# A change to a kernel

A Trainium2 kernel in raw Bass. Each change is traced through the code before it is run; then its result is given, and at the end why.

## The inputs

From the reference program:

~~~python
kernel_name = 'mk_gnn_resnorm_d1_gnn_r32_c59dbb'
_drawn_inputs = setup_inputs
def setup_inputs(seed: int=0):
    np.random.seed(seed)
    _w = jnp.asarray
    def _rec_inputs():
        import jax
        import jax.numpy as jnp
        _gk = jax.random.key(seed)
        x = -0.0003713 + 1 * jax.random.normal(jax.random.fold_in(_gk, 1), (3125, 256), jnp.float32)
        src = jax.random.randint(jax.random.fold_in(_gk, 2), (50000,), 0, 3125, jnp.int32)
        dst = jax.random.randint(jax.random.fold_in(_gk, 3), (50000,), 0, 3125, jnp.int32)
        _o = jnp.argsort(dst, stable=True)
        src = src[_o]
        dst = dst[_o]
        edge_type_8 = jax.random.randint(jax.random.fold_in(_gk, 12), (50000,), 0, 8, jnp.int32)
        return (x, src, dst, edge_type_8)
    x, src, dst, edge_type_8 = _rec_inputs()
    def _L0_gnn_setup():
        import jax, jax.numpy as jnp
        import numpy as np
        N, E = (50000, 25000)
        IN = HID = OUT = 256
        K = 3
        def _gcn_norm(edge_index, num_nodes):
            row, col = (edge_index[0], edge_index[1])
            deg = jax.ops.segment_sum(jnp.ones((edge_index.shape[1],), jnp.float32), col, num_segments=num_nodes)
            dis = jnp.where(deg > 0, jax.lax.rsqrt(jnp.maximum(deg, 1.0)), 0.0)
            return dis[row] * dis[col]
        def _tagconv(x, src, dst, norm, W, b):
            out = x @ W[0]
            h = x
            for k in range(1, K + 1):
                msg = norm[:, None] * h[src]
                h = jax.ops.segment_sum(msg, dst, num_segments=x.shape[0])
                out = out + h @ W[k]
            return out + b
        key = jax.random.key(seed)
        ks = jax.random.split(key, 9)
        s = 0.02
        return {'x': jax.random.normal(ks[0], (N, IN), dtype=jnp.float32), 'edge_index': jax.random.randint(ks[1], (2, E), 0, N, dtype=jnp.int32), 'edge_type': jax.random.randint(ks[2], (E,), 0, 8, dtype=jnp.int32), 'W1': jax.random.normal(ks[3], (K + 1, IN, HID), dtype=jnp.float32) * s, 'b1': jnp.zeros((HID,), dtype=jnp.float32), 'W2': jax.random.normal(ks[4], (K + 1, HID, HID), dtype=jnp.float32) * s, 'b2': jnp.zeros((HID,), dtype=jnp.float32), 'W3': jax.random.normal(ks[5], (K + 1, HID, OUT), dtype=jnp.float32) * s, 'b3': jnp.zeros((OUT,), dtype=jnp.float32)}
    _L0_gnn_all = _L0_gnn_setup()
    _L0_gnn_in = {k: v for k, v in _L0_gnn_all.items() if k in ('W1', 'b1', 'W2', 'b2', 'W3', 'b3')}
    del _L0_gnn_all
    return {'x': x, 'src': src, 'dst': dst, 'edge_type_8': edge_type_8, 'L0_gnn_W1': _L0_gnn_in['W1'], 'L0_gnn_b1': _L0_gnn_in['b1'], 'L0_gnn_W2': _L0_gnn_in['W2'], 'L0_gnn_b2': _L0_gnn_in['b2'], 'L0_gnn_W3': _L0_gnn_in['W3'], 'L0_gnn_b3': _L0_gnn_in['b3']}
def setup_inputs(seed=0):
    import zlib
    import numpy as np
    out = dict(_drawn_inputs(seed))
    spreads = {'L0_gnn_b1': (0.0, 0.544), 'L0_gnn_b2': (0.0, 0.1), 'L0_gnn_b3': (0.0, 0.1)}
    factors = {'L0_gnn_W1': 3.608}
    for name, (base, spread) in spreads.items():
        noise = np.random.default_rng([zlib.crc32(name.encode()), seed]).standard_normal(out[name].shape)
        drawn = base * np.exp(spread * noise) if base else spread * noise
        out[name] = jnp.asarray(drawn.astype(out[name].dtype))
    for name, factor in factors.items():
        out[name] = (out[name] * factor).astype(out[name].dtype)
    return out
~~~

## The kernel

This version passes the check below. Parts that the changes do not touch are left out, as marked.

~~~python
from contextlib import ExitStack
import concourse.bass as bass
from concourse import mybir
P = 128
N = 3125
E = 50000
F = 256
NT = 25
NP = NT * P
TAIL = N - (NT - 1) * P
EVEN = TAIL // 16 * 16
WIN = 128
GRAN = 16
GD = 5
GS = 4
GW = GS * GD
TD = 19
ND = TD * P
DENSE = [*range(TD), NT - 1]
TAILAT = (NT - 1) * P
BH = GS * -(-ND // GW)
BT = TAILAT // GD
NTB = -(-N // GD) - BT
NW = BH + NTB
NG = -(-NW // GS)
NC = BH * GD
TC = TAILAT - BT * GD
NQ = 3
QW = 5
QK = -(-BH // P)
HALF = 64
GH = 32
GV = 5
PG = 2
PW = PG * GV
PF = PW - 1
NPAIR = -(-(N - ND) // (PG * GH))
NE = NPAIR * PW
NR = NE + NTB
NHOP = 2 * (NT - 1 - TD)
NGA = NHOP * PF
NST = GV * (NT - TD)
LONG = ((0, 2), (0, 0), (1, 0))
WG = WIN // GRAN
FULL = (GV - 1) * WG
NSLOT, NFIRST = 24, 16
SGW = 18
FIRST = {3: 2, 5: 5, 6: 7, 8: 10, 9: 15, 11: 17, 12: 20, 14: 22, 15: 25, 16: 27, 18: 30}
STEPS = {4: 5, 8: 10, 11: 15, 15: 20, 19: 25}
JZ = 1536
HP = 125
HN = N // HP
HV = HN + 1
KQ = 2
QB = 2 * QW + 1
MID = (GD - 1) / 2
VALID = MID * MID + 0.5
KEYS = NT * GD
BV = 8
# ... lines 60 to 68 stand in the diff
LATER = (0, 2, 5, 9, 10, 15)
AHEAD = 9
BEHIND_P = {6: (4, 5), 7: (6,)}
KEYED = {("V", 0, 3, 5): 0, ("V", 0, 3, 15): 1}
BEHIND_V = {3: (0, 1), 5: (2, 3), 6: (4, 5), 7: (6,), 19: (7,), 21: (8,), 23: (9,), 24: (10,)}
SECOND = 11
MARKS = {("V", 0, 3, 1): 3, ("V", 0, 3, 3): 5, ("V", 0, 3, 5): 7, ("V", 0, 3, 9): 9, ("V", 0, 3, 18): 11, ("V", 0, 3, 22): 13}
SPLITS = {("V", 0, 3, 8): 3, ("V", 0, 3, 11): 4, ("V", 0, 3, 14): 5}
PAIRED = (6, 6, 2, 2)
MID_D, MID_G, LEAD = 8, 14, 16
NW1 = 6
AQ = (0, 1, 2)
VL = 2
RB = 4
SC = 64.0
# ... lines 84 to 106 left out
def sequence(L, k):
    most, last = [*range(NST - GV)], [*range(NST - GV, NST)]
    if (L, k) == (0, 2):
        return most[:2 * GV] + last + most[2 * GV:]
    return last + most if (L, k) in LONG else most
def schedule():
    out = [("P", 0, 3, t) for t in range(NT)]
    for L in range(3):
        for k in (2, 1, 0):
            done, at, turned, fresh = [], 0, 0, []
            steps = FIRST if (L, k) == (0, 2) else LONGER if (L, k) in LONG else LAST if (L, k) == (2, 0) else STEPS
            for i, t in enumerate(dense(L, k)):
                if L == 0:
# ... lines 120 to 123 left out
                    out += [("S", 0, k, tile_of(st)) for st in sequence(L, k)[at:steps.get(i, at)] if st % GV == 0]
# ... lines 125 to 131 left out
                for s in sequence(L, k)[at:steps.get(i, at)]:
                    out.append(("G", L, k, s))
# ... lines 134 to 143 left out
def tile_of(s):
    return TD + s // GV
def last_step(s):
    return s % GV == GV - 1
def window(g, v):
    return g * GV + (v if g % PG == 0 else (v + 1) % GV)
def fetches(s):
    v, g = s % GV, P // GH * (s // GV)
    q = P // GH if tile_of(s) < NT - 1 else PG
    d = PF * (g // PG) + q * v
    if v < GV - 1:
        return [(d + j, window(g + j, v)) for j in range(q)]
    return [(d + j, window(g + PG * j, v)) for j in range(q // PG)]
def multiplied(s):
    v, g = s % GV, P // GH * (s // GV)
    q = P // GH if tile_of(s) < NT - 1 else PG
# ... lines 160 to 164 left out
    before = hops[:hops.index((L, k))]
    return NGA * len(before) + PF * sum(hop in LONG for hop in before)
def ring(sched):
    slots, use, before = list(range(NFIRST)), {}, {}
    out = {}
    for L, k, s in (it[1:] for it in sched if it[0] == "G"):
# ... lines 171 to 179 left out
def general_path(nc, x, edges, Ws, bb, vd, out, A8, bank, cst, dg, w, g, lnb, identf, onesf, S, s_msg):
# ... lines 181 to 204 left out
    def opened(e):
        e.sem_inc(S["s_ld"], 1)
# ... lines 207 to 210 left out
    op("pool", lambda e: e.iota(iot, pattern=[[1, PT * P]], base=0, channel_multiplier=0,
# ... lines 212 to 221 left out
    def deg_dve(e, i, n0):
        e.wait_ge(S["s_ld"], i + n0 + 1)
        e.tensor_scalar(oh[:, 0:P], iot[:, 0:P], dlo[:, bass.ds(i, 1)], None, ALU.is_equal)
        e.tensor_scalar(oh[:, P:P + NT], iot[:, 0:NT], dhi[:, bass.ds(i, 1)], None,
                        ALU.is_equal).then_inc(S["s_lp"], 1)
    def deg_pe(e, i, n0):
        e.wait_ge(S["s_lp"], i + n0 + 1)
        e.matmul(DG[:, 0:NT], oh[:, 0:P], oh[:, P:P + NT], start=False, stop=False,
                 skip_group_check=True).then_inc(S["s_ld"], 1)
    loop({"dve": deg_dve, "pe": deg_pe}, 0)
    op("dve", lambda e: e.tensor_copy(dg[:, 0, :], DG[:, 0:NT]))
    op("dve", lambda e: e.tensor_scalar(dg[:, 1, :], dg[:, 0, :], 1.0, None, ALU.max))
    op("act", lambda e: e.activation(dg[:, 2, :], dg[:, 1, :], ACT.Sqrt))
    op("dve", lambda e: e.reciprocal(dg[:, 3, :], dg[:, 1, :]))
    op("dve", lambda e: e.tensor_scalar(dg[:, 4, :], dg[:, 0, :], 1.0, None, ALU.min))
    op("dve", lambda e: e.tensor_tensor(cst[:, 0, :], dg[:, 3, :], dg[:, 4, :], ALU.mult))
    op("dve", lambda e: e.reciprocal(dg[:, 5, :], dg[:, 2, :]))
    op("dve", lambda e: e.tensor_tensor(dg[:, 6, :], dg[:, 5, :], dg[:, 1, :], ALU.mult))
    op("dve", lambda e: e.tensor_tensor(dg[:, 7, :], dg[:, 6, :], dg[:, 2, :], ALU.add))
    op("dve", lambda e: e.tensor_scalar(cst[:, 2, :], dg[:, 7, :], 0.5, None, ALU.mult))
    op("dve", lambda e: e.reciprocal(cst[:, 3, :], cst[:, 2, :]))
# ... lines 243 to 254 left out
    def v_out(t, acc, b):
        op("dve", lambda e: e.tensor_scalar(wt, acc, cst[:, 0, t:t + 1], None, ALU.mult))
# ... lines 257 to 262 left out
    for L in range(3):
# ... lines 264 to 270 left out
        for k in (2, 1, 0):
            for q in range(NQ):
# ... lines 273 to 278 left out
                def hop_dve(e, i, n0, q=q):
                    e.wait_ge(S["s_ld"], i + n0 + 1)
# ... lines 281 to 285 left out
                def hop_pool(e, i, n0, ms=s_msg[loops[0] - 1], src=vd[(k + 1) % 2 if k < 2 else 1]):
                    e.wait_ge(S["s_lp"], 2 * i + n0 + n0 - NCH + 1)
                    e.sem_inc(S["s_pl"], 1)
                    e.indirect_dma_start(msg, None, src[:, :],
                                         bass.IndirectOffsetOnAxis(ap=smi[:, 0:1], axis=0)).then_inc(ms, 16)
                def hop_pe(e, i, n0, ms=s_msg[loops[0] - 1], tiles=tiles, accs=accs):
# ... lines 292 to 296 left out
                    mm.then_inc(S["s_ld"], 1)
# ... lines 298 to 326 left out
    def run(eng, name):
        turn = 0
        for n, (who, fn, inc) in enumerate(line):
# ... lines 330 to 334 left out
            if who == "loop":
                if name in fn:
# ... lines 337 to 339 left out
                    if name == "pe":
                        eng.wait_ge(S["s_ld"], (inc + 1) * NCH + 1)
# ... lines 342 to 361 left out
def trailing(sched, empty, split):
# ... lines 363 to 366 left out
    def ends():
        return [("V",) + it[1:] for it in waiting]
    for it in sched:
        if it[0] == "G":
# ... lines 371 to 381 left out
        if (L, k) == (0, 2):
            if t in dense(L, k):
# ... lines 384 to 388 left out
                out += gs[:empty] + waiting + gs[empty:split] + ends() + gs[split:] + [("A", DENSE.index(t))]
# ... lines 390 to 400 left out
        held = ("V",) + it[1:] if k > 0 else None
# ... lines 402 to 405 left out
def bass_tag_gnn_layernorm(nc, x, xt, table, heads, edges, Ws, bs, vd, vh, out):
# ... lines 407 to 411 left out
    for it in SCHED:
# ... lines 413 to 418 left out
        elif it[0] == "G":
            if not last_step(it[3]):
                steps += 1
                free_of[it[1:]] = ("s_gm", steps)
# ... lines 423 to 430 left out
    for L, k in HOPS:
        for st in range(NST if (L, k) in LONG else NST - GV):
# ... lines 433 to 436 left out
    with ExitStack() as ctx:
# ... lines 438 to 445 left out
        V = [sb(f"V{i}", [P, NT, 512], F16) for i in range(2)]
        SG = sb("SG", [P, NE, GH], F8)
        KS = sb("KS", [P, NR], I32)
        KD = sb("KD", [P, NR], F16)
        found = sb("found", [4 * NPAIR, 1], F32)
        less = sb("less", [4 * NPAIR, 1], F32)
        per = sb("per", [NR, 8], F32)
        mid = sb("mid", [NR, 2], F32)
        tk = sb("tk", [P, 5, NTB], F32)
        GB = sb("GB", [P, NSLOT, 512], F16)
# ... lines 456 to 462 left out
        thS = sb("thS", [P, GD + 1], F32)
        cS = sb("cS", [P, len(AQ), GD + 1], F32)
        cD = sb("cD", [P, len(AQ), GD], F32)
        dgw = sb("dgw", [P, QW, GD], F32)
        dgh = sb("dgh", [P, QW, GD], F16)
        thr = sb("thr", [P, 2, QW], F32)
        idx = sb("idx", [P, 8], I32)
        dg = sb("dg", [P, 8, NT], F32)
        cst = sb("cst", [P, 8, NT], F32)
# ... lines 472 to 479 left out
        onesf = sb("onesf", [P, 2], F32)
        v1 = V[1][:, :, :].rearrange("p a b -> p (a b)")
# ... lines 482 to 490 left out
        v0 = V[0][:, :, :].rearrange("p a b -> p (a b)")
# ... lines 492 to 496 left out
        OG = v0[0:HP, 8704:8704 + HV * 4 * NPAIR].rearrange("p (u j v) -> p u j v", u=U2, v=VL)
        iotaQ = gb[:, 0:QB * VL].rearrange("p (j v) -> p j v", v=VL)
        iotaG = gb[:, 64:64 + 4 * NPAIR * VL].rearrange("p (j v) -> p j v", v=VL)
        rules = gb[0:1, 2048:2048 + 16 * NR].bitcast(F32).rearrange("p (d r) -> p d r", r=NR)
        ruled = gb[0:8, 5632:5632 + 2 * NR].bitcast(F32)
        place = gb[0:NR, 4096:4096 + 2 * P].bitcast(F32)
        mine = gb[0:4 * NPAIR, 4608:4608 + 8 * NR].bitcast(F32).rearrange("p (j r) -> p j r", r=NR)
        places = gb[:, 1344:1344 + GD * P + GD - 1]
        m_low, m_from, m_past = (gb[0:HALF, 512 + P * i:512 + P * (i + 1)] for i in range(3))
        G = g1[:, 8960:8960 + 4 * P * (QW + 1)].bitcast(I32).rearrange("p (q s e) -> p q s e", q=QW + 1, s=2)
        wf, tf = (z[:, :, :].rearrange("p a b -> p (a b)") for z in (w, t1))
        gf = v0[:, 10240:10240 + 2 * P * QW].bitcast(F32)
# ... lines 509 to 526 left out
            if before:
                user[e] = before[-1]
        last_init = max(e for e in range(NT) if bank_of[e] > 4)
        PB = [bank[bank_of[e]] for e in range(len(p_of))]
        def first_acc(t):
            at = F * (t % 2) if t < len(PAIRED) else 0
            return bank[bank_of[pe_no[(0, 3, t)]]][0:P if t < NT - 1 else HALF, at:at + F]
        def x_part(c, half):
            a, b = XC[c], XC[c + 1]
            return (gT[:, a:b, :, half, :], xT[:, F * a:F * b].rearrange("p (t c n) -> p t c n", c=2, n=P))
        TB = bank[3:5]
        CB = bank[3]
        BB = bank[5:7]
# ... lines 540 to 546 stand in the diff
        s_xt = [sem(f"s_xt{i}") for i in range(2)]
        s_x = [sem(f"s_x{i}") for i in range(len(XC) - 1)]
        s_ol = [sem(f"s_ol{i}") for i in range(RB)]
        s_msg = [sem(f"s_msg{i}") for i in range(9 * NQ)]
        s_gl = [sem(f"s_gl{i}") for i in range(QW + 1)]
        s_vd = [sem(f"s_vd{i}") for i in range(2)]
        s_gb = [sem(f"s_gb{i}") for i in range(NSLOT)]
        split = [w[:, i, :].bitcast(F16).rearrange("p (c h m) -> p c h m", c=2, h=2) for i in range(2)]
        def landings(L, t):
            return 16 * len([key for key, i in x_no.items()
                             if i <= x_no[(L, t)] and n_of[(key[0] - 1, 0, key[1])] % 2 == n_of[(L - 1, 0, t)] % 2])
        block = ctx.enter_context(nc.Block())
        general = general_path(nc, x, edges, Ws, bb, vd, out, A8, bank, cst, dg, w, g, lnb, identf, onesf, S, s_msg)
# ... lines 560 to 576 left out
        def _(sp):
# ... lines 578 to 580 left out
            def keep(L, k, n):
# ... lines 582 to 584 left out
                if t < NT - 1:
                    sp.dma_start(vh[b][t * P:t * P + P, :], V[b][:, t, :]).then_inc(s_vd[b], 16)
                    return
                sp.dma_start(vh[b][t * P:t * P + HALF, 0:F], V[b][0:HALF, t, 0:F]).then_inc(s_vd[b], 16)
                sp.dma_start(vh[b][t * P:t * P + HALF, F:512], V[b][HALF:P, t, 0:F]).then_inc(s_vd[b], 16)
            def flip(L, t):
                if by_queue(L, t):
                    n = n_of[(L - 1, 0, t)]
                    sp.wait_ge(S["s_yl"], x_no[(L, t)] + 1)
                    sp.dma_start_transpose(gT[:, t].rearrange("p c h m -> p (c h) m"),
                                           split[n % 2].rearrange("p c h m -> p (c h m)")).then_inc(s_xt[n % 2], 16)
# ... lines 596 to 621 left out
            sp.wait_ge(S["s_pc"], SPREAD)
            sp.dma_start(ruled, rules).then_inc(S["s_rl"], 16)
# ... lines 624 to 662 left out
        def _(pool):
            iota = dict(channel_multiplier=0, allow_small_or_imprecise_dtypes=True)
            pool.memset(ones16[:, :], 1.0).then_inc(S["s_cst"], 1)
            pool.iota(iotaB, pattern=[[1, P], [0, VL]], base=0, **iota).then_inc(S["s_cst"], 1)
            pool.iota(iotaQ, pattern=[[1, QB], [0, VL]], base=0, **iota).then_inc(S["s_cst"], 1)
            pool.memset(gb[0:HALF, 512:512 + 3 * P], 1.0).then_inc(S["s_cst"], 1)
            pool.wait_ge(S["s_cst"], 4)
            pool.affine_select(out=m_low, in_=m_low, compare_op=ALU.is_gt, fill=0.0, base=0,
                               pattern=[[1, P]], channel_multiplier=-1).then_inc(S["s_cst"], 1)
            pool.affine_select(out=m_from, in_=m_from, compare_op=ALU.is_ge, fill=0.0, base=0,
                               pattern=[[-1, P]], channel_multiplier=1).then_inc(S["s_cst"], 1)
            pool.affine_select(out=m_past, in_=m_past, compare_op=ALU.is_gt, fill=0.0, base=-HALF,
                               pattern=[[1, P]], channel_multiplier=-1).then_inc(S["s_cst"], 1)
            pool.wait_ge(S["s_cst"], 5)
            pool.affine_select(out=m_low, in_=m_low, compare_op=ALU.is_ge, fill=0.0, base=HALF,
                               pattern=[[-1, P]], channel_multiplier=1).then_inc(S["s_cst"], 1)
            for j, (step, first) in enumerate(((PG * GH, ND), (PG * GH, ND + PG * GH), (PG * GH, ND + GH),
                                               (GD, BT * GD))):
                pool.iota(iotaG[:, NPAIR * j:NPAIR * (j + 1), :], pattern=[[step, NPAIR], [0, VL]], base=first - JZ,
                          **iota).then_inc(S["s_cst"], 1)
            pool.iota(thr[:, 0, :], pattern=[[GD * P, QW]], base=0, channel_multiplier=GD,
                      allow_small_or_imprecise_dtypes=True).then_inc(S["s_cst"], 1)
            pool.memset(identf[:, :], 0.0).then_inc(S["s_cst"], 1)
            pool.wait_ge(S["s_cst"], 14)
            pool.tensor_scalar(thr[:, 1, :], thr[:, 0, :], MID, 0.0, ALU.add, ALU.add).then_inc(S["s_cst"], 1)
# ... lines 688 to 693 stand in the diff
                               pattern=[[0, 1]], channel_multiplier=-1).then_inc(S["s_pc"], 1)
# ... lines 695 to 705 stand in the diff
            pool.wait_ge(S["s_pl5"], 1)
            pool.affine_select(out=places, in_=places, compare_op=ALU.not_equal, fill=1.0, base=GD - 1,
                               pattern=[[-1, GD * P + GD - 1]], channel_multiplier=GD).then_inc(S["s_pl5"], 1)
# ... lines 709 to 722 stand in the diff
            picked(to[:, 0], 0, NPAIR, PW)
            picked(to[:, 1], 2, NPAIR, PW)
            picked(to[:, 2, :, 0:GV - 1], 0, NPAIR, GV - 1)
            picked(to[:, 2, :, GV + 1:PW], 1, NPAIR, GV - 1)
# ... lines 727 to 732 stand in the diff
            steps5 = 0
            def done5(ins):
                nonlocal steps5
                steps5 += 1
                ins.then_inc(S["s_ps5"], 1)
                pool.wait_ge(S["s_ps5"], steps5)
            def factors():
                pool.wait_ge(S["s_dg"], 4)
                pool.wait_ge(S["s_c0"], 1)
                pool.tensor_scalar(cst[:, 1, :], cst[:, 0, :], SC, 0.0, ALU.mult, ALU.add).then_inc(S["s_cs"], 1)
                pool.tensor_scalar(cst[:, 7, :], dg[:, 7, :], 0.5 / SX, 0.0, ALU.mult, ALU.add).then_inc(S["s_sm"], 1)
                pool.tensor_scalar(cst[:, 3, :], dg[:, 5, :], 2.0 / SV, 0.0, ALU.mult, ALU.add).then_inc(S["s_cs"], 1)
                pool.tensor_scalar(cst[:, 4, :], dg[:, 5, :], 2.0 / (SV * SC), 0.0, ALU.mult,
# ... lines 746 to 767 stand in the diff
            def enlarged(t):
                r = P if t < NT - 1 else HALF
                pool.wait_ge(S["s_a2"], t + 1)
                if t >= RB:
# ... lines 772 to 780 stand in the diff
            factors()
            for t in range(RB, 6):
                enlarged(t)
# ... lines 784 to 790 stand in the diff
            for t in range(12, NT):
                enlarged(t)
            pool.wait_ge(S["s_s5"], 2)
            for h, (L, k) in enumerate(HOPS):
                pool.wait_ge(s_vd[vbuf[(L, k + 1)]], 16 * (NT + 1) * (h // 2 + 1))
                was = None
                for st in (it[3] for it in SCHED if it[:3] == ("G", L, k)):
                    for d, p in fetches(st):
                        slot, _, before = RING[fetched(L, k) + d]
                        if before not in (None, was):
                            name, count = free_of[before]
                            pool.wait_ge(S[name], count)
                        was = before
                        pool.indirect_dma_start(GB[:, slot, :], None, vh[vbuf[(L, k + 1)]][:, :],
                                                bass.IndirectOffsetOnAxis(ap=KS[:, p:p + 1], axis=0))\
# ... lines 806 to 808 left out
        def _(act):
            act.wait_ge(S["s_cst"], 1)
            act.activation(lnb[:, 0, 0:1], ones16[:, 0:1], ACT.Sign)
            act.wait_ge(S["s_w"], 16)
            act.activation(Whl[:, 0, :, 3, 0:F], W3, ACT.Copy, scale=SW).then_inc(S["s_whi"], 1)
            def x_high(c):
# ... lines 815 to 817 left out
                if XC[c + 1] > 21:
                    act.wait_ge(S["s_k5"], 2)
                high, xs = x_part(c, 0)
                act.activation(high, xs, ACT.Copy, scale=SX).then_inc(S["s_xh"], 1)
            def w_high(u, high, scratch):
                act.wait_ge(s_xl[u % RB], 16 * (u // RB + 1))
                act.activation(high, xr[:, u % RB, :], ACT.Copy, scale=SV).then_inc(S["s_wi"], 1)
# ... lines 825 to 827 left out
                act.activation(scratch, high, ACT.Copy, scale=SC).then_inc(S["s_wi"], 1)
            def scale_start(k, t):
                act.wait_ge(S["s_pj"], s_no[(0, k, t)] + 1)
                acc = PB[pe_no[(0, k, t)]][:, 0:512 if t < NT - 1 else F]
                act.activation(acc, acc, ACT.Copy, scale=cst[:, 7, t:t + 1]).then_inc(S["s_pm"], 1)
# ... lines 833 to 836 left out
            act.wait_ge(S["s_cst"], 17)
            for q in AQ:
                act.wait_ge(S["s_dl"], q + 1)
                for i in range(GD + 1):
                    n = (q * (GD + 1) + i) * P
                    act.activation(v0[:, n:n + P], gf[:, q * P:(q + 1) * P], ACT.Sign, scale=2.0,
                                   bias=thS[:, i:i + 1], accum_out=cS[:, q, i:i + 1]).then_inc(S["s_sg"], 1)
            act.wait_ge(S["s_cst"], 18)
            act.activation(lnb[:, 1, 0:2], onesf[:, :], ACT.Sqrt)
            act.wait_ge(S["s_gc"], 1)
            act.wait_ge(S["s_pc"], 3)
            act.activation(found[:, :], bank[5][0:4 * NPAIR, 0:1], ACT.Relu, bias=less[:, :]).then_inc(S["s_cp5"], 1)
            act.wait_ge(S["s_dg"], 1)
            act.activation(dg[:, 2, :], dg[:, 1, :], ACT.Sqrt).then_inc(S["s_sq"], 1)
# ... lines 851 to 854 left out
            def columns(gi):
# ... lines 856 to 858 left out
                to = z[:, :, at:at + n * GD]
                act.activation(to.rearrange("p a (g w) -> p a g w", w=GD),
                               BB[gi % 2][:, 0:n * KEYS].rearrange("p (g a w) -> p a g w", a=NT, w=GD),
                               ACT.Copy, saturate=False).then_inc(S["s_ev"], 1)
            def last_rows(i):
                act.wait_ge(S["s_ev"], groups_of(i)[-1] + 1)
                if i == TD:
                    act.wait_ge(S["s_at0"], 1)
                    act.activation(AT[HALF:P, NT - 1, :], AT[0:HALF, NT - 1, :], ACT.Copy,
                                   scale=1.0 / SC).then_inc(S["s_at"], 1)
                    return
                act.activation(A8[HALF:P, NT - 1, i * P:(i + 1) * P], A8[0:HALF, NT - 1, i * P:(i + 1) * P], ACT.Copy,
                               scale=1.0 / SC, saturate=False).then_inc(S["s_at"], 1)
            def scaled(ms):
                act.wait_ge(S["s_nr"], turn(ms[0]) + 1)
                for m in ms:
# ... lines 875 to 882 stand in the diff
                if KEYED.get(was) == 1:
                    kept(1)
                if was and was[:3] == ("V", 0, 3):
                    for gi in BEHIND_V.get(was[3], ()):
                        columns(gi)
                        if gi == groups_of(0)[-1]:
                            last_rows(0)
                if was == ("V", 0, 3, 3):
                    act.wait_ge(S["s_cs"], 4)
                    act.wait_ge(S["s_sm"], 1)
                    act.activation(cst[HALF:P, 7, NT - 1:NT], cst[0:HALF, 7, NT - 1:NT], ACT.Copy).then_inc(S["s_sm"], 1)
                    act.activation(cst[HALF:P, 4, NT - 1:NT], cst[0:HALF, 4, NT - 1:NT], ACT.Copy).then_inc(S["s_sm"], 1)
                if was in SPLITS:
                    x_high(SPLITS[was])
                if was == ("V", 0, 3, 7):
                    act.wait_ge(S["s_sm"], 2)
                    scale_start(2, 0)
                was = it
# ... lines 901 to 911 left out
                if it[0] == "T":
# ... lines 913 to 917 left out
                    act.activation(gT[:, t, :, 0, :], TB[j % 2][:, 0:F].rearrange("p (c m) -> p c m", c=2),
                                   ACT.Copy, scale=1.0 / SC).then_inc(S["s_th"], 1)
# ... lines 920 to 922 left out
                if (L, k) == (0, 3):
                    if what == "V":
# ... lines 925 to 927 left out
                        act.activation(V[0][0:r, t, 0:F], first_acc(t), ACT.Copy,
                                       scale=cst[0:r, 5, t:t + 1]).then_inc(S["s_a2"], 1)
                    continue
                if what == "V":
# ... lines 932 to 934 left out
                    act.activation(V[vbuf[(L, k)]][0:r, t, 0:F], PB[e][0:r, 0:F], ACT.Copy,
                                   scale=1.0 / SC).then_inc(S["s_a2"], 1)
# ... lines 937 to 940 left out
                    if k == 1 and L < 2 and n < 8:
                        act.wait_ge(S["s_vis"], NG)
                        act.wait_ge(S["s_s5"], 2 + -(-NE // SGW))
# ... lines 944 to 958 left out
                if k > 0:
                    sc = cst[0:r, 0, t:t + 1]
                elif L < 2:
                    sc = 1.0 / SV
                else:
                    sc = cst[0:r, 4, t:t + 1]
                act.activation(t1[0:r, e % RB, :], lo, ACT.Copy, scale=sc).then_inc(S["s_a1"], 1)
                if k == 0 and by_queue(L + 1, t) and L < 2:
                    n = n_of[(L, k, t)]
                    act.wait_ge(S["s_yg"], x_no[(L + 1, t)] + 1)
                    act.activation(split[n % 2][:, :, 0, :], g[:, n % 2, :].rearrange("p (c m) -> p c m", c=2),
                                   ACT.Copy, scale=1.0 / SC).then_inc(S["s_yh"], 1)
# ... lines 971 to 984 left out
        def _(pe):
            def emptied(was):
                if was[1] > 0:
                    pe.wait_ge(S["s_v"], v_no[was] + 1)
                else:
                    pe.wait_ge(S["s_d1"], pe_no[was] - NT + 1)
# ... lines 991 to 1005 left out
            pe.wait_ge(S["s_cst"], 1)
# ... lines 1007 to 1011 left out
            pe.wait_ge(S["s_cst"], 8)
            pe.wait_ge(S["s_up"], 1)
            for n, (m, a) in enumerate(((m_low, 1), (m_from, 0), (m_past, 2))):
                mm = pe.matmul(bank[7][:, 0:QW], m, upto[:, a:a + 2 * QW - 1:2], start=(n == 0), stop=(n == 2),
# ... lines 1016 to 1018 left out
            for i in range(HN):
                mm = pe.matmul(bank[5][0:4 * NPAIR, 0:1], OG[:, i // VL, :, i % VL], ones16[0:HP, 0:1], start=(i == 0),
# ... lines 1021 to 1037 left out
            pe.wait_ge(S["s_wl"], 1)
# ... lines 1039 to 1042 left out
            for b in range(GD):
                for i in range(GD):
                    at = P * b - i + GD - 1
                    mm = pe.matmul(bank[7][:, b:b + GD * (QW - 1) + 1:GD], places[:, at:at + P], dgh[:, :, i],
                                   start=(b == 0 and i == 0), stop=(i == GD - 1), skip_group_check=True)
            mm.then_inc(S["s_deg"], 1)
            def selected():
                pe.wait_ge(S["s_rl"], 16)
                pe.wait_ge(S["s_dg"], 2)
                pe.matmul(bank[7][0:NR, 0:8], ruled, identf[0:8, 0:8], start=True, stop=False, skip_group_check=True)
                pe.wait_ge(S["s_pc"], RULED)
                pe.wait_ge(S["s_cp5"], 1)
                for j in range(4):
                    mm = pe.matmul(bank[7][0:NR, 4 + j:5 + j], mine[:, j, :], found[:, :], start=False, stop=(j == 3),
# ... lines 1057 to 1068 left out
            pe.wait_ge(S["s_cst"], 16)
# ... lines 1070 to 1073 left out
            def turned():
                pe.wait_ge(S["s_k5"], 2)
# ... lines 1076 to 1079 left out
                mm.then_inc(S["s_t5"], 1)
# ... lines 1081 to 1099 left out
            def started(k, t):
# ... lines 1101 to 1104 left out
                if t == 0:
                    pe.wait_ge(S["s_cp5"], 2)
# ... lines 1107 to 1120 left out
            def gather(L, k, st):
# ... lines 1122 to 1132 left out
                for j, (d, p) in enumerate(multiplied(st)):
                    if (L, k) == (0, 2):
                        pe.wait_ge(S["s_s5"], 3 + p // SGW)
# ... lines 1136 to 1145 left out
                mm.then_inc(S["s_ps" if last_step(st) else "s_gm"], 1)
            def work(it, within={}):
# ... lines 1148 to 1153 left out
                if it[0] == "T":
# ... lines 1155 to 1161 left out
                    elif j == 1:
                        pe.wait_ge(S["s_s5"], 2)
# ... lines 1164 to 1198 left out
                if k < 3 and t == NT - 1:
                    src = V[vbuf[(L, k + 1)]]
                    if (L, k) == (0, 1):
                        pe.wait_ge(S["s_at"], len(DENSE))
# ... lines 1203 to 1211 left out
                elif k < 3:
                    src = V[vbuf[(L, k + 1)]]
# ... lines 1214 to 1216 left out
                    for n, a in enumerate(order[(L, k + 1)] if t == 0 else range(NT)):
# ... lines 1218 to 1230 left out
                        if (L, k) == (0, 2):
                            pe.wait_ge(S["s_at"], t + 1)
# ... lines 1233 to 1236 left out
            def reckon(L, k, t):
# ... lines 1238 to 1240 left out
                if (L, k, n_of[(L, k, t)]) == (2, 0, 19):
                    pe.wait_ge(S["s_ck"], 2)
                    pe.matmul(CB[0:1, 128:130], onesf[:, 0:1], chk[:, 34:36], start=True, stop=True)
                    pe.matmul(CB[0:1, 130:131], onesf[0:17, 0:1], chk[0:17, 21:22], start=True, stop=True)
                    pe.matmul(CB[0:1, 131:132], onesf[:, 0:1], chk[:, 22:23], start=True,
                              stop=True).then_inc(S["s_pk"], 1)
            within, starts, hop_over = {}, [], False
            for it in SCHED:
# ... lines 1249 to 1255 left out
                elif it[0] == "S":
                    place = MID_G if starts else LEAD if it[1:] == (0, 2, DENSE[1]) else MID_D
                    starts.append(it)
                    within.setdefault(place, []).append(it)
# ... lines 1260 to 1271 left out
        def _(dve):
            kk = 0
            def link(ins):
                nonlocal kk
                kk += 1
                ins.then_inc(S["s_wk"], 1)
# ... lines 1278 to 1288 left out
            dve.tensor_scalar(hs, hI, float(-JZ), 0.0, ALU.add, ALU.add).then_inc(S["s_hs"], 1)
            dve.wait_ge(S["s_cst"], 3)
# ... lines 1291 to 1303 left out
            dve.tensor_scalar(idx[:, 0:QW], bank[7][:, 0:QW], -1.0, 0.0, ALU.add, ALU.max).then_inc(S["s_idx"], 1)
            dve.wait_ge(S["s_cst"], 12)
            dve.wait_ge(S["s_hs"], 6)
            dve.tensor_tensor(OG, marks(iotaG, 0, U2, 4 * NPAIR), headed(hs, 0, U2, 4 * NPAIR),
                              ALU.is_gt).then_inc(S["s_og"], 1)
            dve.wait_ge(S["s_whi"], 1)
            dve.scalar_tensor_tensor(Whl[:, 0, :, 3, F:512], W3, SW, Whl[:, 0, :, 3, 0:F], ALU.mult,
                                     ALU.subtract).then_inc(S["s_wl"], 1)
            def x_low(c):
                dve.wait_ge(S["s_xh"], c + 1)
                (high, xs), (low, _) = x_part(c, 0), x_part(c, 1)
                dve.scalar_tensor_tensor(low, xs, SX, high, ALU.mult, ALU.subtract).then_inc(S["s_xd"], 1)
            def w_low(u, low, scratch):
                dve.wait_ge(S["s_wi"], 2 * u + 2)
                dve.scalar_tensor_tensor(low, xr[:, u % RB, :], SV * SC, scratch, ALU.mult,
                                         ALU.subtract).then_inc(S["s_wq"], 1)
            for c in range(2):
                x_low(c)
            def distance(q):
                dve.wait_ge(s_gl[q], 16)
                dve.tensor_tensor(gf[:, q * P:(q + 1) * P], G[:, q, 1, :], thr[:, 1, q:q + 1].broadcast_to([P, P]),
                                  ALU.subtract).then_inc(S["s_dl"], 1)
                dve.wait_ge(S["s_dl"], q + 1)
            def degrees(q):
                for i in range(GD):
                    at = 3072 + (GD * (q - len(AQ)) + i) * P
# ... lines 1330 to 1332 left out
            def keyed(c, half):
# ... lines 1334 to 1336 left out
                s_ = G[:, KQ * c:KQ * (c + 1), 0, :]
# ... lines 1338 to 1345 left out
                link(dve.scalar_tensor_tensor(kf, ai, float(GD), dl, ALU.mult, ALU.add))
# ... lines 1347 to 1352 left out
            dve.wait_ge(S["s_cst"], 15)
# ... lines 1354 to 1359 left out
            for q in range(len(AQ), QW):
# ... lines 1361 to 1364 left out
            dve.wait_ge(S["s_sg"], len(AQ) * (GD + 1))
            link(dve.tensor_tensor(cD[:, :, :], cS[:, :, 0:GD], cS[:, :, 1:GD + 1], ALU.subtract))
            dve.tensor_scalar(dgw[:, 0:len(AQ), :], cD[:, :, :], 0.5, None, ALU.mult).then_inc(S["s_dw"], 1)
            dve.wait_ge(S["s_dw"], 2)
            dve.tensor_copy(dgh[:, :, :], dgw[:, :, :]).then_inc(S["s_dw"], 1)
            x_low(2)
            nd = 0
            def dl_(ins):
                nonlocal nd
                nd += 1
                ins.then_inc(S["s_dd"], 1)
                dve.wait_ge(S["s_dd"], nd)
            dve.wait_ge(S["s_deg"], 1)
            dve.tensor_scalar(dg[:, 1, :], bank[7][:, 0:NT], 1.0, None, ALU.max).then_inc(S["s_dg"], 1)
# ... lines 1379 to 1384 stand in the diff
            dl_(dve.tensor_tensor(dg[:, 6, :], dg[:, 5, :], dg[:, 1, :], ALU.mult))
            dl_(dve.tensor_tensor(dg[:, 7, :], dg[:, 6, :], dg[:, 2, :], ALU.add))
            dve.wait_ge(S["s_c0"], 1)
            dve.scalar_tensor_tensor(cst[:, 5, :], dg[:, 7, :], 0.5 * SV / (SX * SW), cst[:, 0, :], ALU.mult,
                                     ALU.mult).then_inc(S["s_c5"], 1)
            dve.scalar_tensor_tensor(cst[:, 6, :], dg[:, 7, :], 0.5 * SV * SC / (SX * SW), cst[:, 0, :], ALU.mult,
                                     ALU.mult).then_inc(S["s_c5"], 1)
            dve.tensor_scalar(cst[:, 2, :], dg[:, 7, :], 0.5 * SC, None, ALU.mult).then_inc(S["s_cs"], 1)
            dve.reciprocal(dg[:, 5, :], dg[:, 7, :]).then_inc(S["s_dg"], 1)
            nb = 0
            def onehots(gi):
                nonlocal nb
                while nb < NB and BV * nb <= GS * (gi + 1) - 1:
# ... lines 1398 to 1411 left out
            def chosen(c):
                p0, p1 = SGW * c, min(SGW * c + SGW, NE)
                if c == 0:
                    dve.wait_ge(S["s_s5"], 2)
                dve.tensor_tensor(SG[:, p0:p1, :], iotaB[:, 0:GH, 0].unsqueeze(1).broadcast_to([P, p1 - p0, GH]),
                                  KD[:, p0:p1].unsqueeze(2).broadcast_to([P, p1 - p0, GH]),
                                  ALU.is_equal, saturate=False).then_inc(S["s_s5"], 1)
            dve.wait_ge(S["s_b"], 48)
            nst = nam = 0
            def largest(col, ap, axis):
                nonlocal nst
                dve.tensor_reduce(stat[:, col:col + 1], ap, axis, ALU.max,
# ... lines 1424 to 1435 left out
            def verdict_maxima():
# ... lines 1437 to 1443 left out
                dl_(dve.tensor_reduce(chk[:, 34:35], dg[:, 0, :], AX.X, ALU.add))
                n = NE
                kd, inside = KD[:, 0:n], t1[:, 0, 0:n]
                dl_(dve.tensor_scalar(inside, kd, 0.0, None, ALU.is_ge))
                dl_(dve.scalar_tensor_tensor(t1[:, 0, P:P + n], kd, float(GH), inside, ALU.is_lt, ALU.mult))
                dl_(dve.tensor_reduce(chk[:, 32:33], t1[:, 0, P:P + n], AX.X, ALU.add))
                dl_(dve.tensor_reduce(chk[:, 33:34], dg[:, 0, 0:TD], AX.X, ALU.add))
# ... lines 1451 to 1460 left out
            def turned():
                dve.wait_ge(S["s_t5"], 1)
                dve.tensor_copy(KS[:, :], TB[1][:, 0:NR]).then_inc(S["s_s5"], 1)
                dve.tensor_copy(KD[:, :], TB[1][:, P:P + NR]).then_inc(S["s_s5"], 1)
            def tail_keys():
                s_, d_ = KS[:, NE:NR], KD[:, NE:NR]
                ai, bi = tk[:, 0, :].bitcast(I32), tk[:, 1, :].bitcast(I32)
                dl, sq, kf = tk[:, 2, :], tk[:, 3, :], tk[:, 4, :]
                dve.wait_ge(S["s_s5"], 2)
# ... lines 1470 to 1473 left out
                link(dve.tensor_scalar(dl, d_, -MID, -float(HALF), ALU.add, ALU.max))
                link(dve.tensor_copy(KBb[:, BH:NW], bi))
                link(dve.tensor_tensor(sq, dl, dl, ALU.mult))
                link(dve.scalar_tensor_tensor(kf, ai, float(GD), dl, ALU.mult, ALU.add))
                link(dve.scalar_tensor_tensor(dl, sq, VALID, kf, ALU.max, ALU.add))
                link(dve.tensor_scalar(KKb[:, BH:NW], dl, MID - VALID, None, ALU.add))
            was = None
            for it in trailing([it for it in SCHED if it[0] != "S"], 4, 6):
                if was == ("V", 0, 3, 3):
                    dve.wait_ge(S["s_cs"], 4)
                if was in MARKS:
                    onehots(MARKS[was])
                if was in SPLITS:
                    x_low(SPLITS[was])
                if was in KEYED:
                    if KEYED[was] == 0:
# ... lines 1490 to 1493 left out
                if was == ("V", 0, 3, NT - 3):
                    turned()
                was = it
# ... lines 1497 to 1499 left out
                if it[0] == "A":
                    if SGW * it[1] < NE:
# ... lines 1502 to 1518 left out
                if (L, k) == (0, 3):
                    if what == "V":
                        r = P if t < NT - 1 else HALF
                        lo = V[0][:, t, F:512] if t < NT - 1 else V[0][HALF:P, t, 0:F]
# ... lines 1523 to 1525 left out
                        dve.scalar_tensor_tensor(lo, first_acc(t), cst[0:r, 6, t:t + 1], t1[0:r, t % RB, :], ALU.mult,
                                                 ALU.subtract).then_inc(S["s_v"], 1)
# ... lines 1528 to 1533 left out
                if k > 0:
                    v = v_no[(L, k, t)]
                    vb = V[vbuf[(L, k)]]
                if what == "V":
# ... lines 1538 to 1548 left out
                    if (L, k) == (0, 1):
                        largest(9 * NT + t, gT[:, t, :, 0, :], AX.XY)
                        largest(v_no[(0, 2, t)], V[vbuf[(0, 2)]][:, t, 0:F], AX.X)
# ... lines 1552 to 1566 left out
                if k > 0:
# ... lines 1568 to 1570 left out
                    dve.scalar_tensor_tensor(hi, hi, cst[0:r, 1, t:t + 1], lt, ALU.mult,
                                             ALU.add).then_inc(S["s_d1"], 1)
                elif L < 2:
# ... lines 1574 to 1582 left out
                    if by_queue(L + 1, t):
                        dve.tensor_scalar(g[0:r, n % 2, :], we, 0.0, None, ALU.max).then_inc(S["s_yg"], 1)
                        dve.wait_ge(S["s_yh"], x_no[(L + 1, t)] + 1)
                        dve.scalar_tensor_tensor(split[n % 2][:, :, 1, :], split[n % 2][:, :, 0, :], -SC,
                                                 g[:, n % 2, :].rearrange("p (c m) -> p c m", c=2),
                                                 ALU.mult, ALU.add).then_inc(S["s_yl"], 1)
# ... lines 1589 to 1594 left out
                else:
# ... lines 1596 to 1640 left out
                    dve.scalar_tensor_tensor(lg[:, :, 10:11], lg[:, :, 6:7], -1.0, lg[:, :, 9:10], ALU.mult,
                                             ALU.mult).then_inc(S["s_nr"], 1)
# ... lines 1643 to 1675 left out
~~~

## The check

Each version is built for the chip and then run in the instruction-level simulator with its race detector on. The run must end, and the outputs must be finite and agree with the reference within bounds. A version can fail by a data race, a semaphore race, a deadlock, NaN or inf, wrong values, a read of memory that it has not written, or a refusal by the build. The simulator fills memory that was never written with NaN and refuses most reads of bytes that still belong to an earlier tile.

## Change 1, to the kernel above

~~~diff
--- before.py
+++ after.py
@@ -60,9 +60,10 @@
 NB = -(-NW // BV)
 NO = 3
 CST = 22
-SPREAD = 17
-RULED = 24
+SPREAD = 19
+RULED = 29
 OUTSIDE = 4096.0
+NEVER = -1048576.0
 LONGER = {2: 5, 5: 10, 8: 15, 12: 20, 15: 25, 18: 30}
 LAST = {4: 5, 8: 10, 11: 15, 15: 20, 18: 25}
 LAG = 3
@@ -540,7 +541,7 @@
         names = ("s_h s_w s_b s_cst s_cnt s_idx s_wk s_ki s_kt s_kb s_ka s_hs s_oh s_up s_og s_gc s_vis s_ev "
                  "s_ob s_dw s_pl5 s_rl s_wq s_wi s_deg s_dg s_sq s_cs s_whi s_xh s_xd s_pj s_pm s_sm s_c0 s_c5 s_hs64 s_ps s_a1 s_d1 s_a2 "
                  "s_v s_g s_tp s_th s_tl s_z s_ln s_sd s_o s_dd s_st s_ck s_pk s_flag s_turn s_lp "
-                 "s_ld s_pl s_at s_at0 s_sg s_dl s_pc s_yg s_yh s_yl s_ps5 s_cp5 s_k5 s_t5 s_s5 s_gm s_nr s_wl").split()
+                 "s_ld s_pl s_at s_at0 s_sg s_dl s_pc s_yg s_yh s_yl s_ps5 s_cp5 s_k5 s_t5 s_s5 s_gm s_nr s_ix s_mi s_pd s_wl").split()
         S = {n: sem(n) for n in names}
         t2 = w[:, 2:4, :]
         s_xl = [sem(f"s_xl{i}") for i in range(RB)]
@@ -688,6 +689,11 @@
             pool.affine_select(out=identf[:, :], in_=identf[:, :], compare_op=ALU.not_equal, fill=1.0, base=0,
                                pattern=[[-1, P]], channel_multiplier=1).then_inc(S["s_cst"], 1)
             pool.iota(thS[:, :], pattern=[[-2, GD + 1]], base=GD, **iota).then_inc(S["s_cst"], 1)
+            pool.memset(onesf[:, :], 1.0).then_inc(S["s_cst"], 1)
+            pool.wait_ge(S["s_idx"], 1)
+            for q in range(QW):
+                pool.indirect_dma_start(G[:, q, :, :].rearrange("p s e -> p (s e)"), None, table[:, :],
+                                        bass.IndirectOffsetOnAxis(ap=idx[:, q:q + 1], axis=0)).then_inc(s_gl[q], 16)
             pool.memset(less[:, :], -1.0).then_inc(S["s_pc"], 1)
             pool.wait_ge(S["s_pc"], 1)
             pool.affine_select(out=less[:, :], in_=less[:, :], compare_op=ALU.is_ge, fill=-float(FULL), base=NPAIR - 1,
@@ -695,11 +701,6 @@
             pool.wait_ge(S["s_pc"], 2)
             pool.affine_select(out=less[:, :], in_=less[:, :], compare_op=ALU.is_ge, fill=-1.0, base=2 * NPAIR - 1,
                                pattern=[[0, 1]], channel_multiplier=-1).then_inc(S["s_pc"], 1)
-            pool.memset(onesf[:, :], 1.0).then_inc(S["s_cst"], 1)
-            pool.wait_ge(S["s_idx"], 1)
-            for q in range(QW):
-                pool.indirect_dma_start(G[:, q, :, :].rearrange("p s e -> p (s e)"), None, table[:, :],
-                                        bass.IndirectOffsetOnAxis(ap=idx[:, q:q + 1], axis=0)).then_inc(s_gl[q], 16)
             pool.memset(mine, 0.0).then_inc(S["s_pc"], 1)
             pool.memset(rules, 0.0).then_inc(S["s_pc"], 1)
             pool.memset(places, 0.0).then_inc(S["s_pl5"], 1)
@@ -709,14 +710,17 @@
             by = rules[:, :, 0:NE].rearrange("p d (u m) -> p d u m", m=PW)
             to = mine[:, :, 0:NE].rearrange("p j (u m) -> p j u m", m=PW)
             pool.wait_ge(S["s_pc"], 5)
-            for d, a, b in ((0, 1, 1), (1, GRAN, -GRAN), (2, 1, -1), (7, -GRAN * FULL, -1)):
+            for d, a, b in ((1, -GRAN, GRAN), (2, 1, -1), (7, -GRAN * FULL, -1)):
                 pool.memset(by[:, d, :, GV - 1], float(a)).then_inc(S["s_pc"], 1)
                 pool.memset(by[:, d, :, GV], float(b)).then_inc(S["s_pc"], 1)
+            pool.memset(by[:, 5, :, GV - 1:GV + 1], -float(FULL)).then_inc(S["s_pc"], 1)
+            for z in (by[:, 5, :, 0:GV - 1], by[:, 5, :, GV + 1:PW], rules[:, 5, NE:NR]):
+                pool.memset(z, NEVER).then_inc(S["s_pc"], 1)
             pool.iota(by[:, 6, :, 0:GV - 1], pattern=[[0, NPAIR], [WG, GV - 1]], base=0, **iota).then_inc(S["s_pc"], 1)
             pool.iota(by[:, 6, :, GV + 1:PW], pattern=[[0, NPAIR], [WG, GV - 1]], base=0, **iota).then_inc(S["s_pc"], 1)
-            pool.iota(rules[:, 3, 0:NE].rearrange("p (g v) -> p g v", v=GV), pattern=[[GH, NE // GV], [0, GV]],
-                      base=ND, **iota).then_inc(S["s_pc"], 1)
-            pool.iota(rules[:, 3, NE:NR], pattern=[[GD, NTB]], base=BT * GD, **iota).then_inc(S["s_pc"], 1)
+            pool.iota(rules[:, 3, 0:NE].rearrange("p (g v) -> p g v", v=GV), pattern=[[-GH, NE // GV], [0, GV]],
+                      base=-ND - int(OUTSIDE), **iota).then_inc(S["s_pc"], 1)
+            pool.iota(rules[:, 3, NE:NR], pattern=[[-GD, NTB]], base=-BT * GD - int(OUTSIDE), **iota).then_inc(S["s_pc"], 1)
             def picked(z, j, n, width, value=1.0):
                 pool.affine_select(out=z, in_=z, compare_op=ALU.not_equal, fill=value, base=-NPAIR * j,
                                    pattern=[[-1, n], [0, width]], channel_multiplier=1).then_inc(S["s_pc"], 1)
@@ -727,6 +731,9 @@
             picked(mine[:, 2, NE:NR].unsqueeze(2), 3, NTB, 1)
             picked(to[:, 3, :, GV - 1:GV], 0, NPAIR, 1, -float(GRAN))
             picked(to[:, 3, :, GV:GV + 1], 1, NPAIR, 1, float(GRAN))
+            picked(to[:, 2, :, GV - 1:GV + 1], 2, NPAIR, 2)
+            picked(to[:, 3, :, GV - 1:GV], 2, NPAIR, 1, float(GRAN))
+            picked(to[:, 3, :, GV:GV + 1], 2, NPAIR, 1, -float(GRAN))
             pool.iota(place, pattern=[[1, P]], base=0, **iota).then_inc(S["s_pc"], 1)
             for n, many in enumerate((float(E), 0.0, 17.0, float(E))):
                 pool.memset(want[:, n:n + 1], many).then_inc(S["s_cst"], 1)
@@ -746,22 +753,14 @@
                                    ALU.add).then_inc(S["s_cs"], 1)
                 pool.memset(AT[:, :, TC + TAIL:TC + HALF], 0.0).then_inc(S["s_at0"], 1)
             def fetch_edges():
-                pool.wait_ge(S["s_cp5"], 2)
-                done5(pool.tensor_scalar(mid[:, 0:1], per[:, 4:5], float(FULL), per[:, 5:6], ALU.add, ALU.min))
-                done5(pool.tensor_scalar(idx[0:NR, QW:QW + 1], mid[:, 0:1], per[:, 0:1], per[:, 6:7], ALU.mult,
-                                         ALU.add))
+                pool.wait_ge(S["s_ix"], 1)
                 pool.indirect_dma_start(G[0:NR, QW, :, :].rearrange("p s e -> p (s e)"), None, table[:, :],
                                         bass.IndirectOffsetOnAxis(ap=idx[0:NR, QW:QW + 1], axis=0))\
                     .then_inc(s_gl[QW], 16)
-            def place_edges():
-                pool.wait_ge(S["s_pc"], RULED + 1)
-                done5(pool.tensor_scalar(mid[:, 1:2], mid[:, 0:1], per[:, 1:2], per[:, 7:8], ALU.mult, ALU.add))
-                done5(pool.tensor_scalar(place, place, per[:, 2:3], mid[:, 1:2], ALU.mult, ALU.add))
-                done5(pool.tensor_scalar(place, place, -1.0, 0.0, ALU.max, ALU.min))
-                done5(pool.tensor_scalar(place, place, OUTSIDE, per[:, 3:4], ALU.mult, ALU.subtract))
             def pass_edges():
                 pool.wait_ge(S["s_ki"], 1)
                 pool.wait_ge(s_gl[QW], 16)
+                pool.wait_ge(S["s_pd"], 4)
                 pool.tensor_copy(wf[0:NR, 0:P], G[0:NR, QW, 0, :]).then_inc(S["s_k5"], 1)
                 done5(pool.tensor_copy(wf[0:NR, P:2 * P], G[0:NR, QW, 1, :]))
                 pool.tensor_tensor(wf[0:NR, P:2 * P], wf[0:NR, P:2 * P], place, ALU.add).then_inc(S["s_k5"], 1)
@@ -772,9 +771,6 @@
                     pool.wait_ge(S["s_v"], t - RB + 1)
                 pool.tensor_scalar(t1[0:r, t % RB, :], V[0][0:r, t, 0:F], SC, 0.0, ALU.mult,
                                    ALU.add).then_inc(S["s_hs64"], 1)
-            pool.wait_ge(S["s_dg"], 3)
-            done5(pool.tensor_scalar(dg[:, 4, :], dg[:, 0, :], 1.0, 0.0, ALU.min, ALU.add))
-            pool.tensor_tensor(cst[:, 0, :], dg[:, 3, :], dg[:, 4, :], ALU.mult).then_inc(S["s_c0"], 1)
             pool.wait_ge(S["s_kt"], 1)
             for t in range(RB):
                 enlarged(t)
@@ -784,7 +780,6 @@
             fetch_edges()
             for t in range(6, 9):
                 enlarged(t)
-            place_edges()
             for t in range(9, 12):
                 enlarged(t)
             pass_edges()
@@ -875,8 +870,32 @@
                     ln = lnb[0:rows(order[(2, 0)][m]), spot(m), :]
                     y = g[0:rows(order[(2, 0)][m]), m % RB, :]
                     act.activation(y, y, ACT.Identity, scale=ln[:, 9:10], bias=ln[:, 10:11]).then_inc(S["s_o"], 1)
+            def asked():
+                act.wait_ge(S["s_cp5"], 2)
+                act.activation(mid[:, 0:1], per[:, 4:5], ACT.Relu, scale=-1.0, bias=per[:, 5:6]).then_inc(S["s_mi"], 1)
+                act.wait_ge(S["s_mi"], 1)
+                act.activation(idx[0:NR, QW:QW + 1], mid[:, 0:1], ACT.Identity, scale=-1.0,
+                               bias=per[:, 6:7]).then_inc(S["s_ix"], 1)
+                act.activation(mid[:, 1:2], mid[:, 0:1], ACT.Identity, scale=per[:, 1:2],
+                               bias=per[:, 7:8]).then_inc(S["s_mi"], 1)
+            def placed(n):
+                if n == 0:
+                    act.wait_ge(S["s_mi"], 2)
+                    act.wait_ge(S["s_pc"], RULED + 1)
+                    ins = act.activation(place, place, ACT.Identity, scale=per[:, 2:3], bias=mid[:, 1:2])
+                else:
+                    act.wait_ge(S["s_pd"], n)
+                    if n < 3:
+                        ins = act.activation(place, place, ACT.Relu, scale=-1.0, bias=float(n - 1))
+                    else:
+                        ins = act.activation(place, place, ACT.Identity, scale=OUTSIDE, bias=per[:, 3:4])
+                ins.then_inc(S["s_pd"], 1)
             was = None
             for it in trailing(SCHED, 0, 2):
+                if was == ("V", 0, 3, 4):
+                    asked()
+                if was and was[:3] == ("V", 0, 3) and 5 <= was[3] < 9:
+                    placed(was[3] - 5)
                 if was == ("V", 0, 3, 3):
                     act.wait_ge(S["s_gc"], 2)
                     act.activation(per[:, :], bank[7][0:NR, 0:8], ACT.Copy).then_inc(S["s_cp5"], 1)
@@ -1379,6 +1398,9 @@
             dve.tensor_copy(dg[:, 0, :], bank[7][:, 0:NT]).then_inc(S["s_dg"], 1)
             dve.wait_ge(S["s_dg"], 1)
             dve.reciprocal(dg[:, 3, :], dg[:, 1, :]).then_inc(S["s_dg"], 1)
+            dve.wait_ge(S["s_dg"], 3)
+            dve.scalar_tensor_tensor(cst[:, 0, :], dg[:, 0, :], 1.0, dg[:, 3, :], ALU.min,
+                                     ALU.mult).then_inc(S["s_c0"], 1)
             kept(0)
             dve.wait_ge(S["s_sq"], 1)
             dl_(dve.reciprocal(dg[:, 5, :], dg[:, 2, :]))
~~~

### Trace

1. The hunks in order.
 - Constants: `SPREAD` 17 to 19, `RULED` 24 to 29, new `NEVER`.
 - Names: new semaphores s_ix, s_mi, s_pd.
 - Pool: the `onesf` memset and the five table gathers move ahead of the `less` work.
 - Pool, `rules`: row 0 is dropped, row 1 changes sign, row 5 is filled (four memsets), row 3 is negated.
 - Pool, `mine`: three more `picked` calls, one on row 2 and two on row 3.
 - Pool: the arithmetic of `fetch_edges` and all of `place_edges` go; `pass_edges` waits on s_pd; the `dg[:, 4]` and `cst[:, 0]` work goes.
 - ACT: `asked` and `placed` write mid, idx and place.
 - DVE: one instruction writes `cst[:, 0]` and increments s_c0.

2. Are the s_pc totals right? less memset and two selects give 3, then mine 4 and rules 5. The loop has three rows of two memsets: 11. The row 5 pair gives 12 and the three z memsets 15. The row 6 iotas give 17 and the row 3 iotas 19, which is SPREAD. The old seven picks give 26 and the three new ones 29, which is RULED. The place iota makes 30, and `act.wait_ge(S["s_pc"], RULED + 1)` asks for 30. The counts agree.

3. Does the move disturb s_cst? It counts 4, then 5 to 8 for the masks, 9 to 12 for iotaG, 13 thr, 14 identf, 15 thr, 16 identf, 17 thS, 18 onesf. The order on s_cst is the old one. The gathers wait s_idx 1, and DVE's printed waits before it need no s_pc value. The ACT reader of `less` still waits s_pc 3.

4. Index arithmetic. Let A, X, M be `found` of blocks 0, 1, 2. Before, the middle windows took B = min(A+32, M). Now per4 = A and per5 = M-32, so mid0 = D = relu(M-32-A). per6 gets M from the new pick on row 2, and idx = M-D = min(M, A+32). For the other windows row 5 holds -1048576, so mid0 = 0 and idx = per6. The tail columns NE:NR also have NEVER and idx = found of block 3. Same integers.

5. mid1 for window GV-1: before, 16B - 512 - 16A. Now -16D - 512 - 16A + 16M, and M-D = B, so it is equal. For window GV: before, -16B - 1 + 16X; now 16D - 1 + 16X - 16M, equal. Both need the block 0 or 1 entry and the block 2 entry to coexist in row 3 of `mine`.

6. Place: the old chain is c = clamp(x, -1, 0), then 4096c - r. The new one gives relu(-x), then relu(1 - that) = 1+c, then 4096(1+c) + per3 with per3 = -r - 4096. Equal. Biases are 0.0, 1.0 or [NR,1] columns of fp32, ordinary ACT operands.

7. Order on ACT. The per copy comes at was = V3 and `asked` at was = V4, which waits s_cp5 2. idx reads mid0 after s_mi 1. `placed(0)` waits s_mi 2 and s_pc 30; `placed(1..3)` wait s_pd 1, 2, 3. Pool reads idx after s_ix 1 and place after s_pd 4. All closed.

8. Could these waits lock? Pool reaches fetch_edges after enlarged(5), which needs s_a2 of 6, and ACT issued `asked` after V4. Pool reaches pass_edges after enlarged(11), and placed(3) comes at was = V8, above any `x_high` wait on s_k5. Pool's s_pc 30 comes before its first enlarged. No cycle in the printed lines.

9. DVE `cst[:, 0]`: s_dg reaches 3 by dg1, dg0 and dg3, and the new wait is for 3. The result is min(dg0, 1)*dg3. Pool `factors` waits s_dg 4 and s_c0 1, so the removed s_dg 3 wait is covered. No printed reader of `dg[:, 4]` remains outside general_path, which writes its own.

10. Pool's row 5 memsets: middle, lower, upper and NE:NR are disjoint, and all follow `pool.wait_ge(S["s_pc"], 5)` after the rules memset. Nothing overlaps.

11. Picks on `mine`. The old seven touch rows 0, 1, 2 (0:GV-1), 2 (GV+1:PW), 2 (NE:NR), 3 (GV-1) and 3 (GV): seven disjoint areas, each needing only the fence at s_pc 5. The new `picked(to[:, 2, :, GV - 1:GV + 1], 2, ...)` is also disjoint. Then comes `picked(to[:, 3, :, GV - 1:GV], 2, NPAIR, 1, float(GRAN))`, with `out=z, in_=z` over exactly the columns that the seventh-group pick `picked(to[:, 3, :, GV - 1:GV], 0, ...)` wrote through the whole partition range. The last call repeats this for GV:GV+1. Each reads and rewrites what an earlier Pool select wrote.

12. Does a wait separate them? `picked` contains only `affine_select(...).then_inc(S["s_pc"], 1)`, and all ten calls stand in printed lines with no `wait_ge` between. The first write is increment 25 and its rereader is 28; GV is 26 and 29. The last Pool wait on s_pc is for 5. The Trainium skill's GPSIMD reference says completion does not hold back the next Pool instruction; its proven stale case is across cores, while here each core rereads its own partitions, so silicon may give right values. The kernel itself fences every comparable rewrite: `less` with waits 1 and 2, `m_low` with `wait_ge(S["s_cst"], 5)`, identf with 14, and done5 chains. A detector that orders same-engine accesses by semaphores sees a read-after-write and a write-after-write unordered.

13. Later readers are fine: `mine` is read by PE after s_pc 29. That wait does not order the picks against each other.

14. Weighing: arithmetic, counts and cross-engine waits close. The one open pair is the repeated in-place select on row 3 of `mine`, unfenced on every schedule and early in the run. The forecast is a reported data race there; the remaining doubt is whether Pool's program order on identical partitions is accepted.

Verdict before the run: it fails with a data race (chance of passing: 17 in 100).

### Result

The version failed with a data race.

~~~text
RaceCondition: Single-core race (core 0)
READ(GB) without proper synchronization with prior op WRITE(GB) which is Pool instruction #55, but this READ is only synchronized with Pool instructions through #34.
Prior Instruction I-1483 :  PL TensorScalarAffineSelect out=[dt.float32@GB_set+2671:[[6144, 44], [10, 11]]] in=[R[Pool_val_-1048576000_1484], dt.float32@GB_set+2671:[[6144, 44], [10, 11]]] base=0 pattern=[[-1, 11], [0, 1]] channel_multiplier=1 compare_op=AluOpType.not_equal fill_value=nan  update:S[s_pc]++1
Current Instruction I-1492 :  PL TensorScalarAffineSelect out=[dt.float32@GB_set+2671:[[6144, 44], [10, 11]]] in=[R[Pool_val_1098907648_1493], dt.float32@GB_set+2671:[[6144, 44], [10, 11]]] base=-22 pattern=[[-1, 11], [0, 1]] channel_multiplier=1 compare_op=AluOpType.not_equal fill_value=nan  update:S[s_pc]++1
~~~

## Trying a fix

Steps 11 and 12 found it: I-1483 is the GV - 1 pick filling -16.0 (increment 25), I-1492 its block 2 repeat (increment 28, base -22). Pool is synchronized only through #34, short of #55. The GV pair, 26 and 29, has the same fault; one wait before both repeats must cover 26.

~~~diff
--- before.py
+++ after.py
@@ -733,4 +733,5 @@
             picked(to[:, 3, :, GV:GV + 1], 1, NPAIR, 1, float(GRAN))
             picked(to[:, 2, :, GV - 1:GV + 1], 2, NPAIR, 2)
+            pool.wait_ge(S["s_pc"], RULED - 2)
             picked(to[:, 3, :, GV - 1:GV], 2, NPAIR, 1, float(GRAN))
             picked(to[:, 3, :, GV:GV + 1], 2, NPAIR, 1, -float(GRAN))
~~~

RULED - 2 is 27, the number of s_pc increments issued before the wait, so both first writes of row 3 (25 and 26) have completed before either repeat reads. All 27 come from earlier Pool instructions, so it cannot lock, and SPREAD, RULED and RULED + 1 keep their meaning. What remains is a second fault that the early stop hid, such as one in the moved ACT work or in left-out lines; the traced waits there close. Chance of passing: 82 in 100.

The patched version passed the check.

The patched version passed in the simulator and was not run on a chip. The patch cures the fault: the one wait orders both block 2 repeats of row 3 behind the picks that they reread. The pass also bears out the rest of the change. The wait for 27 includes the row 2 pick, one increment more than the pairs need, so that pick's overlap with the repeats is given up.

## Why change 1 failed

The deciding rule is the checker's, from its message: a Pool read of bytes that an earlier Pool instruction wrote needs a wait or an explicit drain covering that writer; queue order does not count. Before the change each area of `mine` was picked once, after the fence at `s_pc` 5, so no pick needed another's result. On a chip the harm is unclear: both selects share a start partition, so each core rereads its own partitions.

The trace in hindsight. The trace's forecast was right, and steps 11 and 12 decided it. Step 11 is false in "the seventh-group pick": the `-float(GRAN)` pick on GV-1 is the sixth, increment 25, as step 12 counts; the seventh, 26, is GV. Step 14's "The one open pair" is one short: increments 25 and 28 are one pair, and 26 and 29 another, as step 12 counts. Recounting the rest gives 19, 26, 29 and 30 on `s_pc`, and the index and place algebra holds. The failure settles the doubt left in step 14: the checker does not accept Pool's program order on identical partitions. Step 12's "silicon may give right values" stays open. Step 8's deadlock search covered printed lines only; the patched version passed with that same code plus one wait, which settles it in the simulator.

To carry over. When an in-place Pool select is added to a run of selects that were safe because their areas were disjoint, compare its columns with every earlier one and look for a wait on the earlier increment before it. A shared counter that rises without a wait orders nothing between them for the checker.
